# A change to a kernel

A Trainium2 kernel in raw Bass. Each change is traced through the code before it is run; then its result is given, and at the end why.

## The inputs

From the reference program:

~~~python
kernel_name = 'mk_xattn_ffn_d1_seqx_r4_5a5a89'
~~~

The reference program's inputs, by name, type and shape:

~~~text
x: float32 [4, 512, 256]
ctx_1024: float32 [4, 512, 256]
L0_xattn_Wq: float32 [256, 256]
L0_xattn_bq: float32 [256]
L0_xattn_Wk: float32 [256, 256]
L0_xattn_bk: float32 [256]
L0_xattn_Wv: float32 [256, 256]
L0_xattn_bv: float32 [256]
L0_xattn_Wo: float32 [256, 256]
L0_xattn_bo: float32 [256]
L0_ffn_w1: float32 [1024, 256]
L0_ffn_b1: float32 [1024]
L0_ffn_w2: float32 [256, 1024]
L0_ffn_b2: float32 [256]
~~~

## The kernel

This version passes the check below. Parts that the changes do not touch are left out, as marked.

~~~python
from contextlib import ExitStack
import concourse.bass as bass
from concourse import mybir
ALU = mybir.AluOpType
ACT = mybir.ActivationFunctionType
AX = mybir.AxisListType
F32 = mybir.dt.float32
F32R = mybir.dt.float32r
BF16 = mybir.dt.bfloat16
P = 128
B, S, D = 4, 512, 256
H, DH = 16, 16
F = 1024
REACH = 64
EPS = 1e-5
BIG = 3.0e38
C = D // P
TT = S // P
FC = F // P
QB = 32
NB = S // QB
WB = 2 * REACH // QB + 1
WIN = WB * QB
UNITS = 4
HU = H // UNITS
PER_BANK = 3
NWIN = UNITS * NB
STEPS = -(-NWIN // PER_BANK)
AHEAD = 3
RING = 6
TPAD = REACH // QB
TJ = NB + 2 * TPAD
SCALE = DH ** -0.5
C_IDENT, C_QUAD, C_HEAD, C_DELTA, C_EDGE = 0, 128, 256, 264, 296
C_END = C_EDGE + 2 * QB
def windows_of(t):
    return [(n // NB, n % NB, n - PER_BANK * t)
            for n in range(PER_BANK * t, min(PER_BANK * (t + 1), NWIN))]
def runs_of(t):
    out = []
    for u, j, slot in windows_of(t):
        if out and out[-1][0] == u:
            out[-1][2] += 1
        else:
            out.append([u, j, 1, slot])
    return out
def finished_blocks(t):
    out = []
    for u, j, n, _ in runs_of(t):
        before = max(0, j - TPAD)
        after = NB if j + n == NB else max(0, j + n - TPAD)
        if after > before:
            out.append((u, before, after))
    return out
def last_step(u):
    return (NB * (u + 1) - 1) // PER_BANK
class Banks:
    def __init__(self, names):
        self.place, self.uses = {}, [0] * 8
        for name, i in names:
            self.place[name] = (i, self.uses[i])
            self.uses[i] += 1
T1_AT = (9, 12)
FILL_AT = {STEPS: ("k", 0), STEPS + 1: ("q", 0), STEPS + 2: ("q", 1)}
HALF = S // 2
def bank_uses(prefetch, attention=True, weights=False):
    next_scores = [(("scores of next", t), t) for t in range(AHEAD)]
    if not attention:
        return Banks([(("k", 0), 3), (("k", 1), 4), (("norm1_t", 0), 5), (("norm1_t", 1), 0),
                      (("q", 0), 1), (("q", 1), 2), (("v", 0), 3), (("v", 1), 4)] + next_scores)
    names = []
    for t in range(STEPS + AHEAD + 1):
        if AHEAD <= t < STEPS:
            names.append((("scores", t), t % RING))
        for u in range(UNITS):
            if t - AHEAD - 1 == (NB * u) // PER_BANK:
                names.append((("context", u), 6 + u % 2))
        if prefetch and t in T1_AT:
            names.append((("norm1_t", T1_AT.index(t)), (t + 2) % RING))
        if prefetch and t in FILL_AT:
            names.append((FILL_AT[t], t % RING))
    names += [(("k", 1), 1), (("v", 0), 2)] * prefetch + [("alpha1", 3)] * weights
    names += [(("attn_out", i), (4, 5, 3, 0)[i]) for i in range(TT)]
    names += [(("v", 1), 1)] * prefetch + [("alpha2", 5)] * weights
    names += next_scores * prefetch
    names += [(("norm2_t", 0), 3), (("norm2_t", 1), 4)]
    names += [(("hidden", i), (5, 3, 4)[i % 3]) for i in range(FC)]
    return Banks(names + [(("ffn_out", i), 6 + i) for i in range(2)])
DVE_OWN = 60
def xattn_ffn_kernel(nc, x, ctx_t, wq_t, wk_t, wv_t, wo_t, w1_t, w2_t, cols, rows, consts, out):
    START, FIRST = bank_uses(True, attention=False), bank_uses(True, weights=True)
    LOOP, LAST = bank_uses(True), bank_uses(False)
    with ExitStack() as ctx:
        def sb(name, shape, dt=F32):
            return ctx.enter_context(nc.sbuf_tensor(name, shape, dt))
        def sem(name):
            return ctx.enter_context(nc.semaphore(name))
        bank = [ctx.enter_context(nc.psum_tensor(f"bank{i}", [P, 512], F32)) for i in range(8)]
        wq = sb("wq", [P, C, D])
        wk = sb("wk", [P, C, D])
        wv = sb("wv", [P, C, D])
        wo = sb("wo", [P, C, D])
# ... lines 103 to 111 left out
        alpha2 = sb("alpha2", [P, D])
        col = sb("col", [P, 3 * C + FC])
        bo_row = sb("bo_row", [P, D])
        b2_row = sb("b2_row", [P, D])
        const = sb("const", [P, C_END])
        quad_ones = sb("quad_ones", [P, P], F32R)
        ident16 = sb("ident16", [P, P], BF16)
        edge16 = sb("edge16", [P, 2, QB], BF16)
        ones = sb("ones", [P, P])
        minus_half = sb("minus_half", [P, TT])
        eps = sb("eps", [P, TT])
        wait_slot = sb("wait_slot", [P, 1])
        ident = const[:, C_IDENT:C_IDENT + P]
        head_mask = const[:, C_HEAD:C_HEAD + 2 * HU]
        delta = const[:, C_DELTA:C_DELTA + QB]
        bq, bk, bv, b1 = col[:, 0:C], col[:, C:2 * C], col[:, 2 * C:3 * C], col[:, 3 * C:]
        x_in = sb("x_in", [P, TT, D])
        ctx_in = sb("ctx_in", [P, C, S])
        x_bo = sb("x_bo", [P, TT, D])
        stats1 = sb("stats1", [P, TT, 6])
        mv1 = sb("mv1", [P, TT, 2])
        rstd1 = sb("rstd1", [P, TT])
        norm1 = sb("norm1", [P, TT, D])
        norm1_t = sb("norm1_t", [P, C, S])
        q_t = sb("q_t", [P, C, S + 2 * REACH])
        k_t = sb("k_t", [P, C, S])
        v_t = sb("v_t", [P, C, S])
        k_diag = sb("k_diag", [P, UNITS, NB, P])
        v_ones = sb("v_ones", [P, UNITS, NB, P])
        part_max = sb("part_max", [P, 2, TJ, WB])
        neg_max = sb("neg_max", [P, 2, NB])
        max_diag = sb("max_diag", [P, 2, S + 2 * REACH], F32R)
        probs = sb("probs", [P, 3, PER_BANK, WIN])
# ... lines 145 to 155 left out
        hid_lo = sb("hid_lo", [P, 3, S], F32R)
        const_loaded = sem("const_loaded")
        x_loaded = sem("x_loaded")
        ctx_loaded = sem("ctx_loaded")
        wq_loaded, wk_loaded, wv_loaded = sem("wq_loaded"), sem("wk_loaded"), sem("wv_loaded")
        wo_loaded, w12_loaded = sem("wo_loaded"), sem("w12_loaded")
        rows_loaded = sem("rows_loaded")
        y_free = sem("y_free")
        tables_ready = sem("tables_ready")
        zeros_ready = sem("zeros_ready")
        signs_ready = sem("signs_ready")
        abs_ready = sem("abs_ready")
        filled = [sem(f"filled{i}") for i in range(8)]
        emptied = [sem(f"emptied{i}") for i in range(8)]
        dve_done, pool_done = sem("dve_done"), sem("pool_done")
        stats1_ready, rstd1_ready, norm1_ready = sem("stats1_ready"), sem("rstd1_ready"), sem("norm1_ready")
        k_diag_dve, k_diag_pool, v_ready = sem("k_diag_dve"), sem("k_diag_pool"), sem("v_ready")
        x_bo_ready = sem("x_bo_ready")
        max_ready, shifted = sem("max_ready"), sem("shifted")
        half_read = sem("half_read")
        ctx_raw_ready, attn_ready = sem("ctx_raw_ready"), sem("attn_ready")
        x1_b2_ready = sem("x1_b2_ready")
        stats2_ready, rstd2_ready, norm2_ready = sem("stats2_ready"), sem("rstd2_ready"), sem("norm2_ready")
        n2_hi_ready = sem("n2_hi_ready")
        hid_hi_ready, hid_lo_ready = sem("hid_hi_ready"), sem("hid_lo_ready")
        y_ready = sem("y_ready")
        def part(tile_ap, offset, *dims):
            return bass.AP(tile_ap.tensor, tile_ap.offset + offset, [tile_ap.ap[0], *dims])
        def uses_before(plan, b, name):
            if name[0] == "scores" and name[1] < AHEAD:
                name = ("scores of next", name[1])
                if plan is FIRST:
                    plan = START
                else:
# ... lines 190 to 196 left out
        def of_last_row(plan, b, name):
            i, _ = LOOP.place[name]
            assert FIRST.place[name] == LOOP.place[name] and FIRST.uses[i] == LOOP.uses[i]
            return LOOP, b - 1, name
        def wait_filled(eng, plan, b, name):
            i, before = uses_before(plan, b, name)
            eng.wait_ge(filled[i], before + 1)
            return i
        def wait_read(eng, plan, b, name):
            i, before = uses_before(plan, b, name)
            eng.wait_ge(emptied[i], before + 1)
        class Own:
            def __init__(self, eng, done):
                self.eng, self.done, self.base, self.n = eng, done, 0, 0
            def mark(self, ins):
                self.n += 1
                return ins.then_inc(self.done, 1)
            def wait(self):
                self.eng.wait_ge(self.done, self.base + self.n)
            def enter(self, base):
                self.base, self.n = base, 0
        def tokens(dram, offset):
            return bass.AP(dram.tensor, offset, [[D, P], [P * D, TT], [1, D]])
        def features(dram, offset):
            return bass.AP(dram.tensor, offset, [[S, P], [P * S, C], [1, S]])
        block = ctx.enter_context(nc.Block())
        @block.sync
        def _(sp):
            def load_weights(tile, dram, loaded):
                sp.dma_start(tile, dram.rearrange("(c p) n -> p c n", p=P)).then_inc(loaded, 16)
            sp.dma_start(x_in[:, :, :], tokens(x, 0)).then_inc(x_loaded, 16)
            load_weights(wk[:, :, :], wk_t, wk_loaded)
            sp.dma_start(ctx_in[:, :, :], features(ctx_t, 0)).then_inc(ctx_loaded, 16)
            sp.dma_start(const[:, :], consts).then_inc(const_loaded, 16)
            sp.dma_start(col[:, :], cols).then_inc(const_loaded, 16)
            load_weights(wq[:, :, :], wq_t, wq_loaded)
            load_weights(wv[:, :, :], wv_t, wv_loaded)
            sp.dma_start(bo_row[:, :], rows[0:1, :].partition_broadcast(P)).then_inc(rows_loaded, 16)
            sp.dma_start(b2_row[:, :], rows[1:2, :].partition_broadcast(P)).then_inc(rows_loaded, 16)
            load_weights(w1, w1_t, w12_loaded)
            load_weights(w2, w2_t, w12_loaded)
            load_weights(wo[:, :, :], wo_t, wo_loaded)
            def load_row(next_row, rows_done, projected):
                sp.wait_ge(x_bo_ready, rows_done)
                sp.wait_ge(norm1_ready, rows_done)
                sp.wait_ge(v_ready, projected)
                sp.dma_start(x_in[:, :, :], tokens(x, next_row)).then_inc(x_loaded, 16)
                sp.dma_start(ctx_in[:, :, :], features(ctx_t, next_row)).then_inc(ctx_loaded, 16)
            load_row(S * D, 1, C)
            with sp.Fori(1, B - 1) as b:
                next_row = sp.snap(b * (S * D) + S * D)
                rows_done, projected = sp.snap(b + 1), sp.snap(C * b + C)
                load_row(next_row, rows_done, projected)
        @block.gpsimd
        def _(pool):
            own = Own(pool, pool_done)
            def rstd(stats_ready, made, ready, mv, dst, tiles):
                pool.wait_ge(stats_ready, made)
                own.mark(pool.tensor_tensor(dst[:, tiles], mv[:, tiles, 1], eps[:, tiles], ALU.add))
                own.wait()
                pool.tensor_tensor(dst[:, tiles], dst[:, tiles], minus_half[:, tiles],
                                   ALU.pow).then_inc(ready, 1)
            def add_row(dst, src, row, ready):
                pool.tensor_tensor(dst, src, part(row[:, :], 0, [0, TT], [1, D]), ALU.add).then_inc(ready, 1)
            def k_diag_odd(plan, b, m):
                wait_read(pool, plan, b, ("k", m))
                for p in range(HU):
                    dst = k_diag[:, 2 * m + 1, :, QB * p:QB * (p + 1)]
                    keys = k_t[:, m, :].rearrange("r (j k) -> r j k", k=QB)
                    mask = head_mask[:, 2 * p + 1:2 * p + 2]
                    if p == 0:
                        i = pool.tensor_tensor(dst, keys, part(mask, 0, [0, NB], [0, QB]), ALU.mult)
                    else:
                        i = pool.tensor_scalar(dst, keys, mask, 1.0, ALU.mult, ALU.mult)
                i.then_inc(k_diag_pool, 1)
            def add_bv(b, m, half):
                pool.wait_ge(ctx_raw_ready, 2 * C * b + (2 * m + half + 1))
                q = slice(HALF * half, HALF * (half + 1))
                pool.tensor_tensor(attn_t[:, m, q], num[:, m, q], part(bv[:, m:m + 1], 0, [0, HALF]),
                                   ALU.add).then_inc(attn_ready, 1)
            def iteration(plan, b):
                prefetch = plan is not LAST
                if prefetch:
                    rstd(stats1_ready, b + 2, rstd1_ready, mv1, rstd1, slice(0, TT))
                for m in range(C):
                    for half in range(2):
                        add_bv(b, m, half)
                for half in range(2):
                    rstd(stats2_ready, 2 * b + (half + 1), rstd2_ready, mv2, rstd2,
                         slice(TT // 2 * half, TT // 2 * (half + 1)))
                if prefetch:
                    k_diag_odd(plan, b, 0)
                wait_read(pool, plan, b, ("attn_out", TT - 1))
                if plan is FIRST:
                    wait_filled(pool, plan, b, "alpha2")
                add_row(x1_b2, x1[:, :, :], b2_row, x1_b2_ready)
                if prefetch:
                    k_diag_odd(plan, b, 1)
                    add_row(x_bo[:, :, :], x_in[:, :, :], bo_row, x_bo_ready)
            pool.memset(minus_half[:, :], -0.5)
            pool.memset(eps[:, :], EPS)
            pool.memset(ones[:, :], 1.0)
            pool.memset(v_ones[:, :, :, :], 0.0).then_inc(zeros_ready, 1)
            pool.wait_ge(zeros_ready, 1)
            rstd(stats1_ready, 1, rstd1_ready, mv1, rstd1, slice(0, TT))
            pool.wait_ge(const_loaded, 32)
            for m in range(C):
                k_diag_odd(START, 0, m)
            pool.wait_ge(rows_loaded, 32)
            add_row(x_bo[:, :, :], x_in[:, :, :], bo_row, x_bo_ready)
            iteration(FIRST, 0)
            before = own.n
            with pool.Fori(1, B - 1) as b:
                own.enter((b - 1) * 3 + before)
                iteration(LOOP, b)
# ... lines 312 to 315 left out
        def _(act):
            def copy_norm1_t(plan, b, c):
                i = wait_filled(act, plan, b, ("norm1_t", c))
                act.activation(norm1_t[:, c, :], bank[i][:, :], ACT.Identity).then_inc(emptied[i], 1)
            def project_bias(plan, b, kind, m):
                dst, bias = {"q": (q_dst, bq), "k": (k_dst, bk)}[kind]
                i = wait_filled(act, plan, b, (kind, m))
                act.activation(dst[m], bank[i][:, :], ACT.Identity, bias=bias[:, m:m + 1]).then_inc(emptied[i], 1)
            q_dst = [q_t[:, m, REACH:REACH + S] for m in range(C)]
            k_dst = [k_t[:, m, :] for m in range(C)]
            def exp_step(plan, b, t):
                act.wait_ge(shifted, b * STEPS + (t + 1))
                i, _ = uses_before(plan, b, ("scores", t))
                w = WIN * len(windows_of(t))
                act.activation(probs[:, t % 3, :, :].rearrange("p a b -> p (a b)")[:, 0:w],
                               bank[i][:, 0:w], ACT.Exp, scale=SCALE).then_inc(emptied[i], 1)
            def num_den(plan, b, u, half):
                m, r = u // 2, 64 * (u % 2)
                q = slice(HALF * half, HALF * (half + 1))
                i = wait_filled(act, plan, b, ("context", u))
                if u == 2:
                    act.wait_ge(ctx_raw_ready, 2 * C * b + (half + 1))
                act.activation(num[r:r + 64, m, q], bank[i][r:r + 64, q], ACT.Identity)
                act.activation(den[r:r + 64, q], bank[i][64 - r:128 - r, q],
                               ACT.Identity).then_inc(emptied[i] if half else half_read, 1)
            def size_of_weights(n):
                if n == 0:
                    act.wait_ge(signs_ready, 4)
                w = raw[:, C * F // 2 * n:C * F // 2 * (n + 1)]
                act.activation(w, w, ACT.Abs).then_inc(abs_ready, 1)
            def iteration(plan, b):
                prefetch = plan is not LAST
                for t in range(STEPS + 2):
                    if t < STEPS:
                        exp_step(plan, b, t)
                    if prefetch and t + AHEAD in FILL_AT:
                        project_bias(plan, b, *FILL_AT[t + AHEAD])
                    for u in range(UNITS):
                        if t == last_step(u) + 2:
                            num_den(plan, b, u, 0)
                            num_den(plan, b, u, 1)
                    if prefetch and t + AHEAD in T1_AT:
                        copy_norm1_t(plan, b, T1_AT.index(t + AHEAD))
                    if plan is FIRST and 12 <= t < 16:
                        size_of_weights(t - 12)
                    if plan is not FIRST and t == 6:
                        act.wait_ge(y_ready, b)
                        act.dma_start(tokens(out, (b - 1) * (S * D)), y[:, :, :]).then_inc(y_free, 16)
                if prefetch:
                    project_bias(plan, b, "k", 1)
                for c in range(C):
                    i = wait_filled(act, plan, b, ("norm2_t", c))
                    act.activation(n2_hi[:, c, :], bank[i][:, :], ACT.Identity).then_inc(n2_hi_ready, 1)
                if plan is FIRST:
                    wait_read(act, plan, b, "alpha1")
                for i in range(FC):
                    k = wait_filled(act, plan, b, ("hidden", i))
                    act.activation(hid[:, i % 3, :], bank[k][:, :], ACT.Gelu, bias=b1[:, i:i + 1],
                                   scale=alpha1[:, i:i + 1]).then_inc(emptied[k], 1)
                    wait_read(act, plan, b, ("hidden", i))
                    act.activation(hid_hi[:, i % 3, :], hid[:, i % 3, :],
                                   ACT.Identity).then_inc(hid_hi_ready, 1)
            act.wait_ge(const_loaded, 32)
            for m in range(C):
                project_bias(START, 0, "k", m)
            for c in range(C):
                copy_norm1_t(START, 0, c)
            act.wait_ge(tables_ready, 1)
            for m in range(C):
                project_bias(START, 0, "q", m)
            act.sem_inc(y_free, 16)
            iteration(FIRST, 0)
            with act.Fori(1, B - 1) as b:
                iteration(LOOP, b)
            iteration(LAST, B - 1)
            act.wait_ge(y_ready, B)
            act.dma_start(tokens(out, (B - 1) * S * D), y[:, :, :]).then_inc(y_free, 16)
            act.wait_ge(y_free, 16 * B + 16)
        @block.vector
        def _(dve):
            own = Own(dve, dve_done)
            def statistics(src, stats, mv, stats_ready, tiles):
                for t in tiles:
                    own.mark(dve.bn_stats(stats[:, t, :], src[:, t, :]))
                own.wait()
                dve.memset(wait_slot[:, :], 0.0)
                for t in tiles:
                    i = dve.bn_aggr(mv[:, t, :], stats[:, t, :])
                i.then_inc(stats_ready, 1)
            def normalize(src, mv, rstd, dst, rstd_ready, made, ready, tiles):
                dve.wait_ge(rstd_ready, made)
                for t in tiles:
                    i = dve.tensor_scalar(dst[:, t, :], src[:, t, :], mv[:, t, 0:1], rstd[:, t:t + 1],
                                          ALU.subtract, ALU.mult)
                i.then_inc(ready, 1)
            def k_diag_even(plan, b, m, heads):
                wait_read(dve, plan, b, ("k", m))
                for p in heads:
                    i = dve.tensor_scalar(
                        k_diag[:, 2 * m, :, QB * p:QB * (p + 1)],
                        k_t[:, m, :].rearrange("r (j k) -> r j k", k=QB),
                        head_mask[:, 2 * p:2 * p + 1], None, ALU.mult)
                if HU - 1 in heads:
                    i.then_inc(k_diag_dve, 1)
            def v_transpose(plan, b, m):
                i = wait_filled(dve, plan, b, ("v", m))
                dve.transpose(v_t[:, m, :], bank[i][:, :]).then_inc(emptied[i], 1)
            def v_place(plan, b, m, heads):
                wait_read(dve, plan, b, ("v", m))
                for p in heads:
                    r = slice(QB * p, QB * (p + 1))
                    dst = v_ones[r, 2 * m, 0, DH * p:DH * (p + 1)]
                    i = dve.tensor_copy(
                        part(dst, 0, [NB * P + 64, 2], [P, NB], [1, DH]),
                        v_t[r, m, :].rearrange("k (j s d) -> k s j d", j=NB, s=2))
                if HU - 1 in heads:
                    i.then_inc(v_ready, 1)
            def step_max(plan, b, t, rows_on=0):
                i = wait_filled(dve, plan, b, (("scores", "scores of next")[rows_on], t))
                for u, j, n, slot in runs_of(t):
                    own.mark(dve.tensor_reduce(
                        part_max[:, u % 2, j + TPAD:j + TPAD + n, :].rearrange("p a b -> p (a b)"),
                        bank[i][:, WIN * slot:WIN * (slot + n)].rearrange("p (a b) -> p a b", b=QB),
                        AX.X, ALU.max, apply_transpose=True))
                own.wait()
                for u, i0, i1 in finished_blocks(t):
                    first = part_max[:, u % 2, i0, WB - 1:WB]
                    last = own.mark(dve.tensor_reduce(
                        neg_max[:, u % 2, i0:i1],
                        part(first, 0, [WB, i1 - i0], [WB - 1, WB]),
                        AX.X, ALU.max, negate=True))
                own.wait()
                for u, i0, i1 in finished_blocks(t):
                    n = i1 - i0
                    last = dve.tensor_tensor(
                        max_diag[:, u % 2, REACH + QB * i0:REACH + QB * i1].rearrange("p (a b) -> p a b", b=QB),
                        part(delta, 0, [0, n], [1, QB]),
                        part(neg_max[:, u % 2, i0:i1], 0, [1, n], [0, QB]), ALU.mult)
                last.then_inc(max_ready, 1)
            def reciprocal(q):
                own.mark(dve.reciprocal(den[:, q], den[:, q]))
            def divide(m, half):
                own.wait()
                q = slice(HALF * half, HALF * (half + 1))
                dve.tensor_tensor(num[:, m, q], num[:, m, q], den[:, q], ALU.mult).then_inc(ctx_raw_ready, 1)
            def wait_num_den(plan, b, m, half):
                if half:
                    wait_read(dve, plan, b, ("context", 2 * m))
                    wait_read(dve, plan, b, ("context", 2 * m + 1))
                else:
                    dve.wait_ge(half_read, UNITS * b + (2 * m + 2))
            def sign_of_weights(n):
                if n == 0:
                    dve.wait_ge(w12_loaded, 32)
                neg = x1[:, :, :].rearrange("p t d -> p (t d)")
                w = raw[:, TT * D * n:TT * D * (n + 1)]
                sign = (sign1, sign2)[n // 2][:, :, :].rearrange("p a b -> p (a b)")
                if n:
                    dve.wait_ge(signs_ready, n)
                own.mark(dve.tensor_scalar(neg, w, 0.0, None, ALU.is_lt))
                own.wait()
                dve.scalar_tensor_tensor(out=sign[:, TT * D * (n % 2):TT * D * (n % 2 + 1)], in0=w, scalar=0.0,
                                         in1=neg, op0=ALU.is_gt, op1=ALU.subtract).then_inc(signs_ready, 1)
            def mean_size(plan, name, dst, count):
                i = wait_filled(dve, plan, 0, name)
                dve.tensor_scalar(dst[:, :], bank[i][:, 0:dst.shape[1]], 1.0 / count, None,
                                  ALU.mult).then_inc(emptied[i], 1)
            def residual(plan, b, i):
                k = wait_filled(dve, plan, b, ("attn_out", i))
                dve.tensor_tensor(x1[:, i, :], bank[k][:, 0:D], x_bo[:, i, :], ALU.add).then_inc(emptied[k], 1)
            def statistics2(plan, b, half):
                tiles = range(TT // 2 * half, TT // 2 * (half + 1))
                for i in tiles:
                    wait_read(dve, plan, b, ("attn_out", i))
                statistics(x1, stats2, mv2, stats2_ready, tiles)
            def scale_out(plan, b, i):
                k = wait_filled(dve, *of_last_row(plan, b, ("ffn_out", i)))
                dve.tensor_tensor(norm2[:, 2 * i:2 * i + 2, :], bank[k][:, :].rearrange("p (t d) -> p t d", d=D),
                                  part(alpha2[:, :], 0, [0, 2], [1, D]), ALU.mult).then_inc(emptied[k], 1)
            def finish_row(plan, b):
                for i in range(2):
                    wait_read(dve, *of_last_row(plan, b, ("ffn_out", i)))
                dve.wait_ge(x1_b2_ready, b)
                dve.wait_ge(y_free, 16 * b)
                dve.tensor_tensor(y[:, :, :], norm2[:, :, :], x1_b2[:, :, :], ALU.add).then_inc(y_ready, 1)
            def iteration(plan, b):
                prefetch = plan is not LAST
                recip_at = (last_step(1) + AHEAD + 3, last_step(1) + AHEAD + 5)
                if plan is not FIRST:
                    for i in range(2):
                        scale_out(plan, b, i)
                for t in range(AHEAD, STEPS):
                    step_max(plan, b, t)
                    if plan is not FIRST and t == 4:
                        finish_row(plan, b)
                    if prefetch and t == 5:
                        dve.wait_ge(x_loaded, 16 * b + 32)
                        statistics(x_in, stats1, mv1, stats1_ready, range(TT))
                    if prefetch and t == 7:
                        normalize(x_in, mv1, rstd1, norm1, rstd1_ready, b + 2, norm1_ready, range(TT))
                    if plan is FIRST and 8 <= t < 12:
                        sign_of_weights(t - 8)
                    for half in range(2):
                        for piece in range(2):
                            if t == recip_at[half] + piece:
                                if piece == 0:
                                    wait_num_den(plan, b, 0, half)
                                q0 = HALF * half + HALF // 2 * piece
                                reciprocal(slice(q0, q0 + HALF // 2))
                                if piece == 1:
                                    divide(0, half)
                if prefetch:
                    k_diag_even(plan, b, 0, range(HU))
                for half in range(2):
                    wait_num_den(plan, b, 1, half)
# ... lines 531 to 554 left out
                for i in range(FC):
                    if prefetch:
# ... lines 557 to 559 left out
                        elif i < 5:
                            v_place(plan, b, 0, heads)
                        elif i == 5:
                            k_diag_even(plan, b, 1, range(HU))
                        else:
                            v_place(plan, b, 1, heads)
                    dve.wait_ge(hid_hi_ready, b * FC + (i + 1))
                    dve.tensor_tensor(hid_lo[:, i % 3, :], hid[:, i % 3, :], hid_hi[:, i % 3, :].bitcast(F32),
# ... lines 568 to 571 left out
            dve.memset(q_t[:, :, REACH + S:], 0.0)
            dve.wait_ge(x_loaded, 16)
            statistics(x_in, stats1, mv1, stats1_ready, range(TT))
            dve.wait_ge(const_loaded, 32)
            dve.tensor_copy(quad_ones[:, :], const[:, C_QUAD:C_QUAD + P])
            dve.tensor_copy(ident16[:, :], ident)
            dve.tensor_copy(edge16[:, :, :].rearrange("p a b -> p (a b)"),
                            const[:, C_EDGE:C_END]).then_inc(tables_ready, 1)
            normalize(x_in, mv1, rstd1, norm1, rstd1_ready, 1, norm1_ready, range(TT))
            for m in range(C):
                k_diag_even(START, 0, m, range(HU))
            dve.wait_ge(zeros_ready, 1)
            for m in range(C):
                for u in (2 * m, 2 * m + 1):
                    dve.tensor_copy(part(v_ones[:, u, 0, 64 * (1 - u % 2):], 0, [P, NB], [DH, HU], [1, DH]),
                                    part(const[:, C_QUAD:], 0, [0, NB], [QB, HU], [0, DH]))
                v_transpose(START, 0, m)
                v_place(START, 0, m, range(HU))
            for t in range(AHEAD):
                step_max(START, -1, t, 1)
            iteration(FIRST, 0)
            before = own.n
            with dve.Fori(1, B - 1) as b:
                own.enter((b - 1) * DVE_OWN + before)
                iteration(LOOP, b)
                assert own.n == DVE_OWN, own.n
            own.enter((B - 2) * DVE_OWN + before)
            iteration(LAST, B - 1)
            for i in range(2):
# ... lines 601 to 603 left out
        def _(pe):
            def take(plan, b, name):
                i, before = uses_before(plan, b, name)
                if not (isinstance(before, int) and before == 0):
                    pe.wait_ge(emptied[i], before)
                return i
            def transpose_norm(plan, b, kind, src, c, tiles=range(TT)):
                i, _ = uses_before(plan, b, (kind, c))
                if 0 in tiles:
                    take(plan, b, (kind, c))
                for t in tiles:
                    ins = pe.transpose(bank[i][:, P * t:P * (t + 1)], src[:, t, P * c:P * (c + 1)], ident)
                if TT - 1 in tiles:
                    ins.then_inc(filled[i], 1)
            def project(plan, b, kind, m):
                w, src = {"q": (wq, norm1_t), "k": (wk, ctx_in), "v": (wv, ctx_in)}[kind]
                i = take(plan, b, (kind, m))
                for c in range(C):
                    ins = pe.matmul(bank[i][:, :], w[:, c, P * m:P * (m + 1)], src[:, c, :],
                                    start=(c == 0), stop=(c == C - 1))
                ins.then_inc(filled[i], 1)
            def scores(plan, b, t, rows_on=0):
                i = take(plan, b, (("scores", "scores of next")[rows_on], t))
                b = b + rows_on
                n = len(windows_of(t))
                pe.matmul(part(bank[i][:, 0:1], 0, [WIN, n], [WIN - QB, 2], [1, QB]), ident16[:, :],
                          part(edge16[:, 0, 0:1], 0, [0, n], [QB, 2], [1, QB]),
                          start=True, stop=False, skip_group_check=True)
                for u, j, slot in windows_of(t):
                    if j == 0 and u % 2 == 0:
                        pe.wait_ge(k_diag_dve, C * b + (u // 2 + 1))
                    if j == 0 and u % 2 == 1:
                        pe.wait_ge(k_diag_pool, C * b + (u // 2 + 1))
                    w0 = 1 if j < TPAD else 0
                    w1_ = WB - 1 if j >= NB - TPAD else WB
                    ins = pe.matmul(bank[i][:, WIN * slot + QB * w0:WIN * slot + QB * w1_],
                                    k_diag[:, u, j, :], q_t[:, u // 2, QB * (j + w0):QB * (j + w1_)],
                                    start=False, stop=False, skip_group_check=True)
                ins.then_inc(filled[i], 1)
            def shift(plan, b, t):
                i, _ = uses_before(plan, b, ("scores", t))
                u, j, _ = windows_of(t)[-1]
                last = NB * u + min(j + 2 * TPAD, NB - 1)
                pe.wait_ge(max_ready, b * STEPS + (last // PER_BANK + 1))
                for u, j, n, slot in runs_of(t):
                    ins = pe.matmul(bank[i][:, WIN * slot:WIN * (slot + n)], quad_ones[:, :],
                                    part(max_diag[:, u % 2, QB * j:QB * j + 1], 0, [QB, n], [1, WIN]),
                                    start=False, stop=True, skip_group_check=True)
                ins.then_inc(shifted, 1)
            def context(plan, b, t):
                wait_read(pe, plan, b, ("scores", t))
                for u, j, slot in windows_of(t):
                    if j == 0:
                        take(plan, b, ("context", u))
                        pe.wait_ge(v_ready, C * b + (u // 2 + 1))
                    i, _ = uses_before(plan, b, ("context", u))
                    i0, i1 = max(0, j - TPAD), min(NB, j + TPAD + 1)
                    w0 = i0 - j + TPAD
                    ins = pe.matmul(bank[i][:, QB * i0:QB * i1], v_ones[:, u, j, :],
                                    probs[:, t % 3, slot, QB * w0:QB * (w0 + i1 - i0)],
                                    start=(j == 0), stop=(j == NB - 1), skip_group_check=True)
                    if j == NB - 1:
                        ins.then_inc(filled[i], 1)
            def attention_out(plan, b, i):
                pe.wait_ge(attn_ready, 2 * C * b + (2 * C - 1 + i // (TT // 2)))
                k = take(plan, b, ("attn_out", i))
                for m in range(C):
                    ins = pe.matmul(bank[k][:, 0:D], attn_t[:, m, P * i:P * (i + 1)], wo[:, m, :],
                                    start=(m == 0), stop=(m == C - 1))
                ins.then_inc(filled[k], 1)
            def sums_of_sizes(plan, which):
                k = take(plan, 0, which)
                pe.wait_ge(abs_ready, 2 if which == "alpha1" else 4)
                for i in range(FC):
                    if which == "alpha1":
                        for c in range(C):
                            ins = pe.matmul(bank[k][:, i:i + 1], w1[:, c, P * i:P * (i + 1)], ones[:, 0:1],
                                            start=(c == 0), stop=(c == C - 1))
                    else:
                        ins = pe.matmul(bank[k][:, 0:D], ones[:, :], w2[:, i, :],
                                        start=(i == 0), stop=(i == FC - 1))
                ins.then_inc(filled[k], 1)
            def hidden(plan, b, i):
                k = take(plan, b, ("hidden", i))
                for half in (n2_hi, n2_lo):
                    for c in range(C):
                        if i == 0 and half is n2_hi:
                            pe.wait_ge(n2_hi_ready, C * b + (c + 1))
                        if i == 0 and half is n2_lo:
                            wait_read(pe, plan, b, ("norm2_t", c))
                        ins = pe.matmul(bank[k][:, :], sign1[:, c, P * i:P * (i + 1)], half[:, c, :],
                                        start=(c == 0 and half is n2_hi),
                                        stop=(c == C - 1 and half is n2_lo))
                ins.then_inc(filled[k], 1)
            def ffn_out(plan, b, i):
                for half in (hid_hi, hid_lo):
                    pe.wait_ge(hid_hi_ready if half is hid_hi else hid_lo_ready, b * FC + (i + 1))
                    for t in range(TT):
                        k, _ = uses_before(plan, b, ("ffn_out", t // 2))
                        if i == 0 and t % 2 == 0 and half is hid_hi:
                            take(plan, b, ("ffn_out", t // 2))
                        ins = pe.matmul(bank[k][:, D * (t % 2):D * (t % 2 + 1)],
                                        half[:, i % 3, P * t:P * (t + 1)], sign2[:, i, :],
                                        start=(i == 0 and t % 2 == 0 and half is hid_hi),
                                        stop=(i == FC - 1 and half is hid_lo), skip_group_check=True)
                        if i == FC - 1 and t % 2 and half is hid_lo:
                            ins.then_inc(filled[k], 1)
            def iteration(plan, b):
                prefetch = plan is not LAST
                for t in range(AHEAD, STEPS + AHEAD + 1):
                    if AHEAD <= t < STEPS:
                        scores(plan, b, t)
                    if t > AHEAD:
                        context(plan, b, t - AHEAD - 1)
                    if AHEAD <= t < STEPS + AHEAD:
                        shift(plan, b, t - AHEAD)
                    if prefetch and t in T1_AT:
                        if t == T1_AT[0]:
                            pe.wait_ge(norm1_ready, b + 2)
                        transpose_norm(plan, b, "norm1_t", norm1, T1_AT.index(t))
                    if prefetch and t in FILL_AT:
                        if t == STEPS:
                            for c in range(C):
                                wait_read(pe, plan, b, ("norm1_t", c))
                            pe.wait_ge(ctx_loaded, 16 * b + 32)
                        project(plan, b, *FILL_AT[t])
                if plan is FIRST:
                    pe.wait_ge(wo_loaded, 16)
                if prefetch:
                    project(plan, b, "k", 1)
                    project(plan, b, "v", 0)
                if plan is FIRST:
                    sums_of_sizes(plan, "alpha1")
                for i in range(TT):
                    attention_out(plan, b, i)
                if prefetch:
                    project(plan, b, "v", 1)
                if plan is FIRST:
                    sums_of_sizes(plan, "alpha2")
                if prefetch:
                    scores(plan, b, 0, 1)
                for half in range(2):
                    if half and prefetch:
                        for t in range(1, AHEAD):
                            scores(plan, b, t, 1)
                    pe.wait_ge(norm2_ready, 2 * b + (half + 1))
                    for c in range(C):
                        transpose_norm(plan, b, "norm2_t", norm2, c,
                                       range(TT // 2 * half, TT // 2 * (half + 1)))
                for i in range(FC + 2):
                    if i < FC:
                        hidden(plan, b, i)
                    if i >= 2:
                        ffn_out(plan, b, i - 2)
            pe.wait_ge(ctx_loaded, 16)
            pe.wait_ge(wk_loaded, 16)
            for m in range(C):
                project(START, 0, "k", m)
            pe.wait_ge(const_loaded, 32)
            pe.wait_ge(norm1_ready, 1)
            for c in range(C):
                transpose_norm(START, 0, "norm1_t", norm1, c)
            for c in range(C):
                wait_read(pe, START, 0, ("norm1_t", c))
            pe.wait_ge(wq_loaded, 16)
            for m in range(C):
                project(START, 0, "q", m)
            pe.wait_ge(wv_loaded, 16)
            for m in range(C):
                project(START, 0, "v", m)
            for m in range(C):
                wait_read(pe, START, 0, ("q", m))
            pe.wait_ge(tables_ready, 1)
            pe.wait_ge(zeros_ready, 1)
            for t in range(AHEAD):
                scores(START, -1, t, 1)
            iteration(FIRST, 0)
            with pe.Fori(1, B - 1) as b:
                iteration(LOOP, b)
            iteration(LAST, B - 1)
def kernel(x, ctx_1024, L0_xattn_Wq, L0_xattn_bq, L0_xattn_Wk, L0_xattn_bk, L0_xattn_Wv, L0_xattn_bv,
           L0_xattn_Wo, L0_xattn_bo, L0_ffn_w1, L0_ffn_b1, L0_ffn_w2, L0_ffn_b2):
    import numpy as np
    import concourse.bacc as bacc
    from concourse.bass_utils import run_bass_kernel_spmd
    def t(a):
        return np.ascontiguousarray(np.asarray(a).T)
    def by_unit(a):
        a = np.asarray(a)
        shape = a.shape
        return np.ascontiguousarray(a.reshape(C, HU, 2, DH, -1).transpose(0, 2, 1, 3, 4).reshape(shape))
    def columns(a):
        return np.asarray(a).reshape(-1, P).T
    r = np.arange(P)
    k, q = r[:, None] % QB, np.arange(QB)[None, :]
    consts = np.concatenate([
        np.eye(P), r[:, None] // QB == r[None, :] // QB, r[:, None] // DH == np.arange(2 * HU)[None, :],
        k == q, np.where(k > q, -BIG, 0.0), np.where(q > k, -BIG, 0.0)], axis=1).astype(np.float32)
    arrays = {
# ... lines 803 to 814 left out
    args = [nc.dram_tensor(name, a.shape, mybir.dt.from_np(a.dtype), kind="ExternalInput").ap()
            for name, a in arrays.items()]
    out = nc.dram_tensor("y_out", (B, S, D), F32, kind="ExternalOutput").ap()
# ... lines 818 to 821 left out
~~~

## The check

Each version is built for the chip and then run in the instruction-level simulator with its race detector on. The run must end, and the outputs must be finite and agree with the reference within bounds. A version can fail by a data race, a semaphore race, a deadlock, NaN or inf, wrong values, a read of memory that it has not written, or a refusal by the build. The simulator fills memory that was never written with NaN and refuses most reads of bytes that still belong to an earlier tile.

## Change 1, to the kernel above

~~~diff
--- before.py
+++ after.py
@@ -66,8 +66,8 @@
 def bank_uses(prefetch, attention=True, weights=False):
     next_scores = [(("scores of next", t), t) for t in range(AHEAD)]
     if not attention:
-        return Banks([(("k", 0), 3), (("k", 1), 4), (("norm1_t", 0), 5), (("norm1_t", 1), 0),
-                      (("q", 0), 1), (("q", 1), 2), (("v", 0), 3), (("v", 1), 4)] + next_scores)
+        return Banks([(("k", 0), 3), (("norm1_t", 0), 5), (("norm1_t", 1), 0), (("k", 1), 4),
+                      (("q", 0), 1), (("v", 0), 5)] + next_scores + [(("q", 1), 3), (("v", 1), 4)])
     names = []
     for t in range(STEPS + AHEAD + 1):
         if AHEAD <= t < STEPS:
@@ -86,6 +86,7 @@
     names += [(("norm2_t", 0), 3), (("norm2_t", 1), 4)]
     names += [(("hidden", i), (5, 3, 4)[i % 3]) for i in range(FC)]
     return Banks(names + [(("ffn_out", i), 6 + i) for i in range(2)])
+WARM_UP = 12
 DVE_OWN = 60
 def xattn_ffn_kernel(nc, x, ctx_t, wq_t, wk_t, wv_t, wo_t, w1_t, w2_t, cols, rows, consts, out):
     START, FIRST = bank_uses(True, attention=False), bank_uses(True, weights=True)
@@ -120,7 +121,7 @@
         ones = sb("ones", [P, P])
         minus_half = sb("minus_half", [P, TT])
         eps = sb("eps", [P, TT])
-        wait_slot = sb("wait_slot", [P, 1])
+        wait_slot = sb("wait_slot", [P, 2])
         ident = const[:, C_IDENT:C_IDENT + P]
         head_mask = const[:, C_HEAD:C_HEAD + 2 * HU]
         delta = const[:, C_DELTA:C_DELTA + QB]
@@ -162,7 +163,7 @@
         rows_loaded = sem("rows_loaded")
         y_free = sem("y_free")
         tables_ready = sem("tables_ready")
-        zeros_ready = sem("zeros_ready")
+        ones_ready, zeros_ready = sem("ones_ready"), sem("zeros_ready")
         signs_ready = sem("signs_ready")
         abs_ready = sem("abs_ready")
         filled = [sem(f"filled{i}") for i in range(8)]
@@ -225,10 +226,7 @@
             def load_weights(tile, dram, loaded):
                 sp.dma_start(tile, dram.rearrange("(c p) n -> p c n", p=P)).then_inc(loaded, 16)
             sp.dma_start(x_in[:, :, :], tokens(x, 0)).then_inc(x_loaded, 16)
-            load_weights(wk[:, :, :], wk_t, wk_loaded)
             sp.dma_start(ctx_in[:, :, :], features(ctx_t, 0)).then_inc(ctx_loaded, 16)
-            sp.dma_start(const[:, :], consts).then_inc(const_loaded, 16)
-            sp.dma_start(col[:, :], cols).then_inc(const_loaded, 16)
             load_weights(wq[:, :, :], wq_t, wq_loaded)
             load_weights(wv[:, :, :], wv_t, wv_loaded)
             sp.dma_start(bo_row[:, :], rows[0:1, :].partition_broadcast(P)).then_inc(rows_loaded, 16)
@@ -239,8 +237,8 @@
             def load_row(next_row, rows_done, projected):
                 sp.wait_ge(x_bo_ready, rows_done)
                 sp.wait_ge(norm1_ready, rows_done)
+                sp.dma_start(x_in[:, :, :], tokens(x, next_row)).then_inc(x_loaded, 16)
                 sp.wait_ge(v_ready, projected)
-                sp.dma_start(x_in[:, :, :], tokens(x, next_row)).then_inc(x_loaded, 16)
                 sp.dma_start(ctx_in[:, :, :], features(ctx_t, next_row)).then_inc(ctx_loaded, 16)
             load_row(S * D, 1, C)
             with sp.Fori(1, B - 1) as b:
@@ -295,10 +293,11 @@
                     add_row(x_bo[:, :, :], x_in[:, :, :], bo_row, x_bo_ready)
             pool.memset(minus_half[:, :], -0.5)
             pool.memset(eps[:, :], EPS)
-            pool.memset(ones[:, :], 1.0)
-            pool.memset(v_ones[:, :, :, :], 0.0).then_inc(zeros_ready, 1)
-            pool.wait_ge(zeros_ready, 1)
+            pool.memset(ones[:, :], 1.0).then_inc(ones_ready, 1)
+            pool.memset(v_ones[:, 0:UNITS // 2, :, :], 0.0).then_inc(zeros_ready, 1)
+            pool.wait_ge(ones_ready, 1)
             rstd(stats1_ready, 1, rstd1_ready, mv1, rstd1, slice(0, TT))
+            pool.memset(v_ones[:, UNITS // 2:, :, :], 0.0).then_inc(zeros_ready, 1)
             pool.wait_ge(const_loaded, 32)
             for m in range(C):
                 k_diag_odd(START, 0, m)
@@ -375,11 +374,16 @@
                     wait_read(act, plan, b, ("hidden", i))
                     act.activation(hid_hi[:, i % 3, :], hid[:, i % 3, :],
                                    ACT.Identity).then_inc(hid_hi_ready, 1)
+            act.dma_start(wk[:, :, :], wk_t.rearrange("(c p) n -> p c n", p=P)).then_inc(wk_loaded, 16)
+            act.dma_start(const[:, :], consts).then_inc(const_loaded, 16)
+            act.dma_start(col[:, :], cols).then_inc(const_loaded, 16)
+            act.wait_ge(ones_ready, 1)
+            act.activation(wait_slot[:, 1:2], ones[:, 0:1], ACT.Exp)
             act.wait_ge(const_loaded, 32)
-            for m in range(C):
-                project_bias(START, 0, "k", m)
+            project_bias(START, 0, "k", 0)
             for c in range(C):
                 copy_norm1_t(START, 0, c)
+            project_bias(START, 0, "k", 1)
             act.wait_ge(tables_ready, 1)
             for m in range(C):
                 project_bias(START, 0, "q", m)
@@ -398,7 +402,7 @@
                 for t in tiles:
                     own.mark(dve.bn_stats(stats[:, t, :], src[:, t, :]))
                 own.wait()
-                dve.memset(wait_slot[:, :], 0.0)
+                dve.memset(wait_slot[:, 0:1], 0.0)
                 for t in tiles:
                     i = dve.bn_aggr(mv[:, t, :], stats[:, t, :])
                 i.then_inc(stats_ready, 1)
@@ -420,6 +424,11 @@
             def v_transpose(plan, b, m):
                 i = wait_filled(dve, plan, b, ("v", m))
                 dve.transpose(v_t[:, m, :], bank[i][:, :]).then_inc(emptied[i], 1)
+            def v_ones_set(m):
+                dve.wait_ge(zeros_ready, m + 1)
+                for u in (2 * m, 2 * m + 1):
+                    dve.tensor_copy(part(v_ones[:, u, 0, 64 * (1 - u % 2):], 0, [P, NB], [DH, HU], [1, DH]),
+                                    part(const[:, C_QUAD:], 0, [0, NB], [QB, HU], [0, DH]))
             def v_place(plan, b, m, heads):
                 wait_read(dve, plan, b, ("v", m))
                 for p in heads:
@@ -513,6 +522,12 @@
                         statistics(x_in, stats1, mv1, stats1_ready, range(TT))
                     if prefetch and t == 7:
                         normalize(x_in, mv1, rstd1, norm1, rstd1_ready, b + 2, norm1_ready, range(TT))
+                    if plan is FIRST and t == 4:
+                        k_diag_even(START, 0, 1, range(HU))
+                    if plan is FIRST and t == 5:
+                        v_ones_set(1)
+                    if plan is FIRST and t == 6:
+                        v_place(START, 0, 1, range(HU))
                     if plan is FIRST and 8 <= t < 12:
                         sign_of_weights(t - 8)
                     for half in range(2):
@@ -578,17 +593,14 @@
             dve.tensor_copy(edge16[:, :, :].rearrange("p a b -> p (a b)"),
                             const[:, C_EDGE:C_END]).then_inc(tables_ready, 1)
             normalize(x_in, mv1, rstd1, norm1, rstd1_ready, 1, norm1_ready, range(TT))
-            for m in range(C):
-                k_diag_even(START, 0, m, range(HU))
-            dve.wait_ge(zeros_ready, 1)
-            for m in range(C):
-                for u in (2 * m, 2 * m + 1):
-                    dve.tensor_copy(part(v_ones[:, u, 0, 64 * (1 - u % 2):], 0, [P, NB], [DH, HU], [1, DH]),
-                                    part(const[:, C_QUAD:], 0, [0, NB], [QB, HU], [0, DH]))
-                v_transpose(START, 0, m)
-                v_place(START, 0, m, range(HU))
-            for t in range(AHEAD):
-                step_max(START, -1, t, 1)
+            k_diag_even(START, 0, 0, range(HU))
+            v_ones_set(0)
+            v_transpose(START, 0, 0)
+            step_max(START, -1, 0, 1)
+            step_max(START, -1, 1, 1)
+            step_max(START, -1, 2, 1)
+            v_place(START, 0, 0, range(HU))
+            v_transpose(START, 0, 1)
             iteration(FIRST, 0)
             before = own.n
             with dve.Fori(1, B - 1) as b:
@@ -713,6 +725,12 @@
                 for t in range(AHEAD, STEPS + AHEAD + 1):
                     if AHEAD <= t < STEPS:
                         scores(plan, b, t)
+                    if prefetch and t in FILL_AT:
+                        if t == STEPS:
+                            for c in range(C):
+                                wait_read(pe, plan, b, ("norm1_t", c))
+                            pe.wait_ge(ctx_loaded, 16 * b + 32)
+                        project(plan, b, *FILL_AT[t])
                     if t > AHEAD:
                         context(plan, b, t - AHEAD - 1)
                     if AHEAD <= t < STEPS + AHEAD:
@@ -721,12 +739,6 @@
                         if t == T1_AT[0]:
                             pe.wait_ge(norm1_ready, b + 2)
                         transpose_norm(plan, b, "norm1_t", norm1, T1_AT.index(t))
-                    if prefetch and t in FILL_AT:
-                        if t == STEPS:
-                            for c in range(C):
-                                wait_read(pe, plan, b, ("norm1_t", c))
-                            pe.wait_ge(ctx_loaded, 16 * b + 32)
-                        project(plan, b, *FILL_AT[t])
                 if plan is FIRST:
                     pe.wait_ge(wo_loaded, 16)
                 if prefetch:
@@ -755,28 +767,30 @@
                         hidden(plan, b, i)
                     if i >= 2:
                         ffn_out(plan, b, i - 2)
+            pe.wait_ge(ones_ready, 1)
+            for i in range(WARM_UP):
+                pe.matmul(bank[7][:, 0:P], ones[:, :], ones[:, :], start=True, stop=True)
             pe.wait_ge(ctx_loaded, 16)
             pe.wait_ge(wk_loaded, 16)
-            for m in range(C):
-                project(START, 0, "k", m)
+            project(START, 0, "k", 0)
             pe.wait_ge(const_loaded, 32)
             pe.wait_ge(norm1_ready, 1)
             for c in range(C):
                 transpose_norm(START, 0, "norm1_t", norm1, c)
+            project(START, 0, "k", 1)
             for c in range(C):
                 wait_read(pe, START, 0, ("norm1_t", c))
             pe.wait_ge(wq_loaded, 16)
-            for m in range(C):
-                project(START, 0, "q", m)
+            project(START, 0, "q", 0)
             pe.wait_ge(wv_loaded, 16)
-            for m in range(C):
-                project(START, 0, "v", m)
-            for m in range(C):
-                wait_read(pe, START, 0, ("q", m))
+            project(START, 0, "v", 0)
+            wait_read(pe, START, 0, ("q", 0))
             pe.wait_ge(tables_ready, 1)
-            pe.wait_ge(zeros_ready, 1)
             for t in range(AHEAD):
                 scores(START, -1, t, 1)
+            project(START, 0, "q", 1)
+            project(START, 0, "v", 1)
+            wait_read(pe, START, 0, ("q", 1))
             iteration(FIRST, 0)
             with pe.Fori(1, B - 1) as b:
                 iteration(LOOP, b)
~~~

### Trace

1. The diff, hunk by hunk.
- `bank_uses`: START becomes k0→3, norm1_t0→5, norm1_t1→0, k1→4, q0→1, v0→5, next scores→0,1,2, q1→3, v1→4.
- `WARM_UP = 12`; `wait_slot` widened to [P, 2]; new semaphore `ones_ready`.
- SP: the wk, const and col loads go. In `load_row` the x_in DMA moves above the `v_ready` wait.
- Pool: the `v_ones` memset is split in two, with an increment each; `ones_ready` is waited on instead.
- ACT: issues three loads, a dummy Exp, and takes k0, norm1_t, k1 in that order.
- DVE: `wait_slot[:, 0:1]`; `v_ones_set`; second-half k_diag, v_ones and v placement move into FIRST at t = 4, 5, 6; the start sequence is reordered.
- PE: the FILL_AT projects move ahead of context and shift; warm-up matmuls into bank 7; start reordered; `wait_ge(zeros_ready, 1)` dropped.

2. START bank counts (bank: uses in order). 0: norm1_t1, scores0. 1: q0, scores1. 2: scores2. 3: k0, q1. 4: k1, v1. 5: norm1_t0, v0. PE issues k0, norm1_t0, norm1_t1, k1, q0, v0, scores 0-2, q1, v1, so each bank is filled in plan order. The takes are: v0 `emptied[5]>=1` (norm1_t0 copy), scores0 `emptied[0]>=1`, scores1 `emptied[1]>=1` (q0 copy), q1 `emptied[3]>=1` (k0 copy), v1 `emptied[4]>=1` (k1 copy). Every bank reuse waits for its reader, so no bank conflict arises here.

3. Do totals carry into FIRST? START totals become 2,2,1,2,2,2 where bank 2 had 2 and bank 5 had 1. Part of `uses_before` is left out. The printed part takes START for scores below AHEAD; the counts come from `Banks` objects, no literal being visible. With totals as the base, FIRST scores 3 needs `emptied[3]>=2` (q1 copy), scores 4 `emptied[4]>=2` (v1 transpose), scores 5 `emptied[5]>=2` (v0 transpose), scores 8 `emptied[2]>=1` (exp 2). Each matches a real increment.

4. Could `emptied` increments from ACT and DVE be unordered? Bank 4: ACT k1 makes 1; PE v1 waits for it; DVE transpose makes 2; PE scores 4 waits for 2; exp 4 makes 3. Bank 5 has the same chain. Increments are serialised through PE.

5. Start-up cycle? ACT: k0, norm1_t0, norm1_t1, k1, `tables_ready`, q0, q1. DVE reaches `tables_ready` after x and const loads only, then normalize needs pool's rstd. Pool's rstd needs stats1 and `ones_ready` only. DVE then does k_diag_even 0 (`emptied[3]>=1`), v_ones_set(0) (`zeros_ready>=1`), v_transpose(0) (`filled[5]>=2`), step_max 0-2 (`filled[0]>=2`, `filled[1]>=2`, `filled[2]>=1`), v_place(0), v_transpose(1) (`filled[4]>=2`). PE's scores 0-2 are windows 0-8, all u = 0, needing `k_diag_dve>=1` and q0. PE q1 and v1 follow without needing more of DVE. ACT's q1 waits `filled[3]>=2`, supplied by PE. The chain runs forward only.

6. Does the late q1 reach its reader? Units 2 and 3 read `q_t[:, 1]` from window 32, step 10. `wait_read(pe, START, 0, ("q", 1))` asks `emptied[3]>=2` before `iteration(FIRST, 0)`. The first three scores read `q_t[:, 0]` behind the q0 wait; the zero edges come from DVE memsets ahead of `tables_ready`, which PE still awaits.

7. The moved second-half work. NWIN = 64, STEPS = 22. At t = 4 DVE does k_diag_even(1), giving `k_diag_dve` 2; PE needs 2 at scores 10. At t = 6 v_place(1) waits `emptied[4]>=2` and makes `v_ready` 2; context needs 2 at step 10, PE t = 14. DVE's step_max 3-6 need scores 3-6 only, whose units 0 and 1 use the first halves. Scores 5 reaches u = 1 and needs `k_diag_pool>=1`, from pool's own stream. No mutual wait results.

8. At t = 5 DVE waits `x_loaded>=32` before v_place(1). If the x_in DMA still stood below `v_ready>=2`, that would be a ring. The diff places `sp.dma_start(x_in...)` above that wait, so it needs only `x_bo_ready>=1` (pool, after k_diag_odd and `rows_loaded`) and `norm1_ready>=1`. Pool's k_diag_odd(1) needs `emptied[4]>=1`, reached early. The ring is broken.

9. Is the earlier x_in overwrite safe? Its readers are statistics and normalize (both before `norm1_ready`) and pool's x_bo addition (`x_bo_ready`). Trip b = 1 waits 2 on both, and b = 2 waits 3. Normalize of each row follows its `x_loaded` wait, so a later load's increments cannot meet that earlier wait. ctx_in still waits for v_ready; v1 is the last reader in START, and PE starts and completes matmuls in program order, as the Trainium skill's TensorE page states, which covers k1 too.

10. v_ones and the dropped PE wait. Pool zeroes units 0-1 (`zeros_ready` 1), then 2-3 (2). `v_ones_set(m)` waits m + 1 and writes units 2m, 2m+1; v_place writes the other 64 columns of each unit. PE reads them only after `v_ready`, incremented by a later DVE instruction that follows the zeros wait. Scores do not read v_ones, so the dropped wait protected only this and `ones`, now covered by `ones_ready`. Pool's rstd reads minus_half and eps: their memsets precede the ones memset, and each Q7 core runs its shares in order while completion needs all eight, per the skill's GPSIMD page, so `ones_ready>=1` covers them.

11. New operands. Warm-up: fp32 `ones` [128,128] twice into `bank[7][:, 0:128]`, one bank, start and stop set, legal. Does its residue leak? Bank 7 is next written by context u = 1, whose j = 0 matmul has `start=True`; the PSUM page says that clears the whole 2 KiB bank's bits over those quadrants, so columns beyond it overwrite first. ACT reads only after `filled[7]`, which the warm-up does not touch. Dummy Exp reads `ones[:, 0:1]` behind `ones_ready` and writes column 1; DVE's memset writes column 0, so they are disjoint. ACT-issued loads are plain HWDGE; const and col still sum to 32, wk to 16.

12. Loop fills. t = 22 k0 in bank 4: take needs scores 16 emptied, whose shift was issued at t = 19. t = 23 bank 5 needs exp 17 (shift at 20), t = 24 bank 0 needs exp 18 (shift at 21). ACT reads k0 after exp 19, whose shift comes just after the k0 project on PE; the project does not need exp 19. Hence no ring. q_t is overwritten only after `filled` from projects issued after scores 21. Norm1_t reads were emptied by ACT at t = 6 and 9.

13. DVE count: the FIRST additions call no `own.mark`, and `before` is taken after FIRST, so the LOOP assertion of 60 stands.

14. Weighing: no failing place was found. The riskiest new access is the x_in load ahead of v_ready together with v_place(1) after the `x_loaded` wait; the waits on `x_bo_ready` and `norm1_ready` close it. Residual doubt lies in the unseen part of `uses_before`. The forecast is a pass.

Verdict before the run: it passes the check (chance of passing: 88 in 100).

### Result

The version passed the check.

## Why change 1 passed

A near version deadlocked:

~~~text
DeadlockException: Deadlock detected!
simulate(): machine quiescent with 73 timeline(s) still parked — deadlock:
  core 0 I-116: parked on SemWait { wait: SyncWait { sync_type: semaphore, id: 133, ant_name: Some("stats1_ready"), wait_mode: sem_ge_imm, wait_value: Some(2), wait_reg: None }, receive_overhead_ns: 35 }
  core 0 I-1857: parked on SemWait { wait: SyncWait { sync_type: semaphore, id: 140, ant_name: Some("max_ready"), wait_mode: sem_ge_imm, wait_value: Some(8), wait_reg: None }, receive_overhead_ns: 29 }
[cut]
~~~

From that version to this one:

~~~diff
--- before.py
+++ after.py
@@ -238,6 +238,6 @@
                 sp.wait_ge(x_bo_ready, rows_done)
                 sp.wait_ge(norm1_ready, rows_done)
+                sp.dma_start(x_in[:, :, :], tokens(x, next_row)).then_inc(x_loaded, 16)
                 sp.wait_ge(v_ready, projected)
-                sp.dma_start(x_in[:, :, :], tokens(x, next_row)).then_inc(x_loaded, 16)
                 sp.dma_start(ctx_in[:, :, :], features(ctx_t, next_row)).then_inc(ctx_loaded, 16)
             load_row(S * D, 1, C)
~~~

The easiest place to break is row 1's `x_in` load. The change moves `v_place(START, 0, 1, range(HU))`, which raises `v_ready` to 2, into `iteration(FIRST, 0)` at t = 6. One step earlier, at t = 5, Vector stops at `dve.wait_ge(x_loaded, 16 * b + 32)`, which is 32. SP's `sp.wait_ge(v_ready, projected)` asks for 2. With the `x_in` DMA below that wait, Vector and SP wait on each other. With `sp.dma_start(x_in...)` above it, the load needs only `x_bo_ready` and `norm1_ready` at 1, both supplied earlier.

The near version differs only in that line, and its message fits. `stats1_ready` at 2 is Pool's first wait in `iteration(FIRST, 0)`, made only after `x_loaded` reaches 32. `max_ready` at 8 is likely PE's `shift` for step 5: its last window has u = 1, j = 1, so `last` = 16 + 5 = 21 and 21 // 3 + 1 = 8. Vector has then made 6: three at start, and steps 3, 4 and 5.

Before the change, both `v_place` calls ran ahead of `iteration(FIRST, 0)`, so the old DMA order was safe. The rule is in the code: each engine's stream stops at its own wait, and this ring had no outside increment.

On a chip. No chip run of this version is shown, and a pass in the simulator leaves that open.

The trace in hindsight. The forecast was right, and step 8 decided it: it found the ring and the moved DMA that breaks it; the near version's deadlock confirms that ring.

Step 7, "need scores 3-6 only", names the direct waits and leaves out PE's own order: PE issues scores 6 after `shift` for step 2, which needs `max_ready` at 5 (12 // 3 + 1), supplied by `step_max` 4, so no ring follows.

Step 10, "v_place writes the other 64 columns of each unit", is false: each partition gets DH = 16 of those 64 columns; the other 48 keep Pool's zeros.

Step 3 rested on the partly left-out `uses_before`; the pass settles that doubt for the simulator.

To carry over. When work that raises a semaphore is moved later on an engine, list every wait that engine meets before it, and check that no other queue holds the increment for one of them behind a wait that needs the moved increment.
